# A change to a kernel

A Trainium2 kernel in raw Bass. Each change is traced through the code before it is run; then its result is given, and at the end why.

## The inputs

From the reference program:

~~~python
kernel_name = 'mk_gps_d1_gnn_r32_6e814c'
~~~

The reference program's inputs, by name, type and shape:

~~~text
x: float32 [3125, 256]
src: int32 [50000]
dst: int32 [50000]
L0_gnn_W: float32 [8, 256, 256]
L0_gnn_att_src: float32 [8, 256]
L0_gnn_att_dst: float32 [8, 256]
L0_gnn_bias_gat: float32 [8, 256]
L0_gnn_gate_weights: float32 [8]
L0_gnn_ln_gamma: float32 [256]
L0_gnn_ln_beta: float32 [256]
L0_gnn_Wo: float32 [256, 256]
L0_gnn_bo: float32 [256]
L0_mix_w_norm1: float32 [256]
L0_mix_w_qkv: float32 [256, 768]
L0_mix_w_out: float32 [256, 256]
L0_mix_b_out: float32 [256]
L0_mix_w_norm2: float32 [256]
L0_ffn_gate_w: float32 [256, 16]
L0_ffn_gate_b: float32 [16]
L0_ffn_w1: float32 [16, 256, 512]
L0_ffn_b1: float32 [16, 512]
L0_ffn_w2: float32 [16, 512, 256]
L0_ffn_b2: float32 [16, 256]
L0_ffn_gamma: float32 [256]
L0_ffn_beta: float32 [256]
~~~

## The kernel

This version passes the check below. Parts that the changes do not touch are left out, as marked.

~~~python
from contextlib import ExitStack
import concourse.bass as bass
from concourse import mybir
P = 128
N, D, H = 3125, 256, 8
KD = D // P
NT = -(-N // P)
NP = NT * P
LAST = N - (NT - 1) * P
NE = 50000
CHUNKS = -(-NE // P)
DW = P // H
WINDOWS = -(-N // DW)
STEPS = CHUNKS + WINDOWS - 1
G, HG = 16, 8
GROUPS = -(-STEPS // G)
SJ = -(-(GROUPS * G) // P)
SP_ = SJ * P
# ... lines 19 to 26 stand in the diff
HD = D // QH
E, F, FK = 16, 512, 512 // P
TILES = 2 * NP // P + E
SLOTS = TILES * P
PART = NP + P
REC = 2 * E + 4
LN_EPS, RMS_EPS, ATT_EPS = 1e-5, 1e-6, 1e-6
# ... lines 34 to 37 left out
AX = mybir.AxisListType
ds = bass.ds
class Count:
    def __init__(self, sem, n=1, base=0):
        self.sem, self.n, self.base = sem, n, base
# ... lines 43 to 48 left out
def wait(eng, count, t, k=None):
    v = count.at(t, k)
    if not isinstance(v, int) or v > 0:
        eng.wait_ge(count.sem, v)
def pipeline(eng, n, stages, U=2, extra=2, between=None):
# ... lines 54 to 57 left out
        for lag, stage in stages:
# ... lines 59 to 69 left out
        for lag, stage in stages:
# ... lines 71 to 73 left out
def tile(T, t, lo, hi):
    return T[:, t, lo:hi] if isinstance(t, int) else T[:, ds(t, 1), lo:hi].rearrange("p t f -> p (t f)")
def col(T, t, n=1):
    return T[:, t * n:t * n + n] if isinstance(t, int) else T[:, ds(t * n, n)]
def row(T, t):
    return T[t * P:(t + 1) * P, :] if isinstance(t, int) else T[ds(t * P, P), :]
def at_row(ap):
    return bass.IndirectOffsetOnAxis(ap=ap, axis=0)
class Line:
    def __init__(self, sem):
        self.sem, self.n = sem, 0
    def on(self, eng):
        self.eng = eng
        return self
    def do(self, ins):
        ins.then_inc(self.sem, 1)
        self.n += 1
        self.eng.wait_ge(self.sem, self.n)
class Loads:
    def __init__(self, sem):
        self.sem, self.n = sem, 0
    def expect(self, n):
        self.n += n
    def wait(self, eng, but=0):
        eng.wait_ge(self.sem, 16 * (self.n - but))
def build(nc, a, out):
    with ExitStack() as top:
        def dram(name, shape, dt=F32):
            return nc.dram_tensor(name, shape, dt, kind="Internal").ap()
        def sb(name, shape, dt=F32, ctx=top):
            return ctx.enter_context(nc.sbuf_tensor(name, shape, dt))
        def ps(ctx, name, shape=(P, 512)):
            return ctx.enter_context(nc.psum_tensor(name, list(shape), F32))
        def sem(name):
            return top.enter_context(nc.semaphore(name))
        node_rows = dram("node_rows", (NP, RW))
# ... lines 110 to 112 left out
        agg_rows = dram("agg_rows", (GROUPS * G, P, D))
        cst = sb("cst", [P, 4 * P + 16 + SJ + 2 * NT + 1 + HG * H + 2 * E + 2 * P + G + 1])
        ident, tri, ones, same_win = (cst[:, i * P:(i + 1) * P] for i in range(4))
# ... lines 116 to 127 left out
        eps = sb("eps", [P, 3])
# ... lines 129 to 133 left out
        qT = both_y.rearrange("p (k n) -> p k n", k=KD)
        y_all = both_y.rearrange("p (t f) -> p t f", f=D)
        node_ctx = ExitStack()
        xna = sb("xna", [P, NT, RW], ctx=node_ctx)
        ad = sb("ad", [P, NT, H], ctx=node_ctx)
        kvd = sb("kvd", [P, KD, P + 4], ctx=node_ctx)
        gw = sb("gw", [P, H], ctx=node_ctx)
# ... lines 141 to 146 stand in the diff
        s_gate = sem("s_gate")
        edge_ctx = ExitStack()
        srcT = sb("srcT", [P, CHUNKS], U32, edge_ctx)
        step_tab = sb("step_tab", [1, SP_ // G, TAB], I32, edge_ctx)
        free_at = sb("free_at", [1, FETCHES], I32, edge_ctx)
# ... lines 152 to 224 left out
                    def store(t, c, r):
                        wait(sp, a_sb, t)
                        sp.sem_inc(s_gate, 1)
                        wait(sp, copied, t)
                        sp.sem_inc(s_gate, 1)
                        sp.dma_start(row(node_rows, t), tile(xna, t, 0, RW)).then_inc(moves.sem, 16)
# ... lines 231 to 468 left out
        ad_step = dram("ad_step", (SP_, P))
        MW = HG * (H + 1)
        top_rows = dram("top_rows", (GROUPS * G, DW * MW + H + 1))
        with ExitStack() as ctx:
            gad = sb("gad", [P, SJ, P], ctx=ctx)
# ... lines 474 to 480 stand in the diff
            eqT = sb("eqT", [P, V2, 2, P], ctx=ctx)
            adb = sb("adb", [P, V2, 3 * P], ctx=ctx)
# ... lines 483 to 486 left out
            after = sb("after", [P, P], ctx=ctx)
# ... lines 488 to 499 left out
            acc = sb("acc", [P, V3, HG, D + 2], ctx=ctx)
# ... lines 501 to 507 left out
            o1 += SJ * DW + SP_
            mall, resetT = flat[:, o1:o1 + SP_], flat[:, o1 + SP_:o1 + 2 * SP_]
            mdT = flat[:, o1 + 2 * SP_:o1 + 4 * SP_].rearrange("p (j d i h) -> p j d i h", d=DW, i=2, h=H)
            pM, pS, pC = ps(ctx, "pM"), ps(ctx, "pS"), ps(ctx, "pC")
            pO = [ps(ctx, f"pO{i}") for i in range(PB)]
# ... lines 513 to 524 stand in the diff
            masks, eqT_ps, eqT_sb = qkv_ps.then(NT, 2), normed.then(NT), copied.then(NT)
            z_ps, z_low, z_sb, stat = elu_e.then(NT), Count(sem("z_low")), v_sb.then(NT), Count(sem("stat"), 9)
            lm_in, chain_ps, share, rs_ps = qk_sb.then(NT), a_sb.then(NT, 2), Count(sem("share"), 2), kv_done.then(NT)
            turned, p_in, tl_in = Count(sem("turned"), 2), Count(sem("p_in")), qT_ps.then(NT)
            td_in_ps, td_in = Count(sem("td_in_ps")), qT_sb.then(NT)
            pw_in, prod, acced, den_in = Count(sem("pw_in"), 2), Count(sem("prod"), G), Count(sem("acced"), G), Count(sem("den_in"))
            md_ps, md_sb = Count(sem("md_ps")), Count(sem("md_sb"))
            UPTO, CHAIN, AFTER, CARRY, TOP, LESS, SCALE, KEEP, LASTS = range(1, 10)
            def groups(stages):
                for tau in range(GROUPS + max(lag for lag, _ in stages)):
# ... lines 535 to 562 stand in the diff
                    dve.memset(dall[:, :], 0.0)
                    dve.memset(adb[:, :, :], 0.0)
                    line.do(dve.memset(co[:, 0:1], -BIG))
                    consts.wait(dve)
                    for k in range(KD):
                        ins = dve.tensor_scalar(betaR[:, k, :], ones, gam[:, 1, k:k + 1], None, ALU.mult)
# ... lines 569 to 627 left out
                        def stage(g):
                            wait(dve, p_in, g)
                            wait(dve, prod, g - 1, (i + 1) * HG)
                            s = slice(i * HG, (i + 1) * HG)
                            dve.tensor_tensor(pw[:, i, :, :].rearrange("p s (d h) -> p s d h", h=H), pexp[:, g % V2, s, :].unsqueeze(2).to_broadcast([P, HG, DW, H]),
                                              eq[:, g % V3, s, :].unsqueeze(3).to_broadcast([P, HG, DW, H]), ALU.mult).then_inc(pw_in.sem, 1)
                        return stage
                    def accumulate(s):
                        def stage(g):
# ... lines 637 to 641 left out
                            if n:
                                dve.wait_ge(acced.sem, n)
                            if s == 0:
                                wait(dve, stat, g, KEEP)
                            before = acc[:, k % V3, s % HG - 1, 0:D + 1] if s % HG else acc[:, (k - 1) % V3, HG - 1, 0:D + 1]
                            dve.scalar_tensor_tensor(out=acc[:, k % V3, s % HG, 0:D + 1], in0=before, scalar=rsc[:, g % V2, s:s + 1],
# ... lines 648 to 655 stand in the diff
                    dve.tensor_tensor(mm_.rearrange("p j (d h) -> p j d h", h=H), ml[:, :, :, 0:H], has.unsqueeze(3).to_broadcast([P, SJ, DW, H]), ALU.add).then_inc(md_sb.sem, 1)
                    line.do(dve.tensor_tensor(resetT, keepT, firstT[:, :], ALU.add))
                    line.do(dve.tensor_scalar(resetT, resetT, -1.0, BIG, ALU.add, ALU.mult))
                    wait(dve, md_ps, 0)
                    for j in range(2):
                        s = slice(j * 4 * P, min((j + 1) * 4 * P, SP_))
                        before = mall[:, 4 * P - 1:4 * P] if j else -BIG
                        ins = dve.tensor_tensor_scan(mall[:, s], resetT[:, s], pO[j][:, 0:s.stop - s.start], before, ALU.add, ALU.max)
# ... lines 664 to 674 left out
                def _(act):
# ... lines 676 to 707 left out
                    def last_flags(g):
                        wait(act, td_in_ps, g - V2)
                        act.activation(topl[:, g % V2, :, H], steps_of(lastT, g), ACT.Copy).then_inc(tl_in.sem, 1)
                    def copy_top(g):
# ... lines 712 to 714 left out
                        act.activation(topd[:, g % V2, :, :], td_ps.rearrange("p (i c) -> p i c", i=2), ACT.Copy).then_inc(td_in.sem, 1)
                    def keep_den(i):
                        def stage(g):
                            k = 2 * g + i
# ... lines 719 to 725 stand in the diff
                    for k in range(KD):
                        mm = pe.matmul(pO[0][:, 0:D], betaR[:, k, :], WoT[:, k, :], start=(k == 0), stop=(k == KD - 1))
                    mm.then_inc(cw_ps, 1)
                    pe.wait_ge(v_cw, 2)
                    def eq_turn(g):
# ... lines 731 to 735 left out
                    def scores(g):
# ... lines 737 to 767 left out
                    def product(lo, hi):
                        def stage(g):
                            for s in range(lo, hi):
                                n = g * G + s
                                if s % 4 == 0:
                                    at[:] = nc.values_load_multi_w_load_instructions(step_tab[0:1, g, s:s + 4], engines=(mybir.EngineType.PE,), min_val=0, max_val=RING - 1,
                                                                                  skip_runtime_bounds_check_because="a chunk's slot")[1]
                                    if s % HG == 0:
                                        wait(pe, pw_in, g, s // HG + 1)
                                        pe.sem_inc(s_gate, 1)
                                if n >= PB:
                                    pe.wait_ge(acced.sem, n - PB + 1)
                                    pe.sem_inc(s_gate, 1)
# ... lines 781 to 788 stand in the diff
                        mm = pe.transpose(pO[j // 4][:, j % 4 * P:(j % 4 + 1) * P], mm_[:, j, :], ident)
                    mm.then_inc(md_ps.sem, 1)
                    for i in (1, 0):
                        wait(pe, md_sb, 1 - i) if i == 0 else wait(pe, den_in, 2 * GROUPS - 1)
# ... lines 793 to 796 left out
                def _(sp):
                    sp.wait_ge(s_gad, 16 * SJ)
                    sp.dma_start(ad_step.rearrange("(j p) n -> p j n", p=P), gad[:, :, :]).then_inc(moves.sem, 16)
                    moves.wait(sp, 1)
                    sp.dma_start(adsd[:, :, :], ad_step.rearrange("(g s) (d h) -> (s d) g h", s=HG, h=H)).then_inc(moves.sem, 16)
                    sp.dma_start(bg[:, :, :], a["bias_gat"].partition_broadcast(P)).then_inc(consts.sem, 16)
                    sp.dma_start(WoT[:, :, :], a["WoT"].rearrange("(k p) n -> p k n", p=P)).then_inc(consts.sem, 16)
# ... lines 804 to 823 stand in the diff
                    for j in range(SJ):
# ... lines 825 to 831 stand in the diff
                    moves.wait(sp)
        edge_ctx.close()
        W = sb("W_again", [P, KD, H, D], ctx=node_ctx)
# ... lines 835 to 993 stand in the diff
            own = sb("own", [P, 2, H, D], ctx=ctx)
            aT = sb("aT", [P, 2, H * KD, P], ctx=ctx)
# ... lines 996 to 1013 left out
            pA = [ps(ctx, f"pa{i}") for i in range(4)]
            pW, pG, pX, pY = ps(ctx, "pW_"), ps(ctx, "pG_"), ps(ctx, "pX_"), ps(ctx, "pY_")
            consts.expect(3)
            s_AG, s_xo = [sem(f"s_AG{c}") for c in range(2)], [sem(f"s_xo{c}") for c in range(2)]
            lr_in, own_in, agg_in, aT_ps = Count(sem("lr_in")), Count(sem("own_in")), Count(sem("agg_in")), Count(sem("aT_ps"), 4)
# ... lines 1019 to 1024 stand in the diff
                return [Count(sem(name + "_sum")), Count(sem(name + "_mom"), 2), Count(sem(name + "_std")), Count(sem(name + "_inv")), Count(sem(name + "_out"))]
            r_sum, r_mom, r_std, r_inv, r_out = r_norm = norm_counts("res")
            y_sum, y_mom, y_std, y_inv, y_out = y_norm = norm_counts("y")
            with nc.Block() as block:
                @block.sync
                def _(sp):
                    sp.dma_start(betb[:, :], a["ffn_beta"].partition_broadcast(P)).then_inc(consts.sem, 16)
                    sp.dma_start(gtw[:, :, :], a["ffn_gate_w"].rearrange("(k p) n -> p k n", p=P)).then_inc(consts.sem, 16)
                    sp.dma_start(gtb[:, :], a["ffn_gate_b"].partition_broadcast(P)).then_inc(consts.sem, 16)
# ... lines 1034 to 1040 stand in the diff
                def _(pool):
                    def gather(t, c, r):
                        wait(pool, agg_in, t - 2)
                        pool.sem_inc(s_gate, 1)
                        pool.tensor_copy(lr[:, c:c + 1], col(last_row, t)).then_inc(lr_in.sem, 1)
                        wait(pool, lr_in, t)
                        pool.sem_inc(s_gate, 1)
                        pool.indirect_dma_start(AG[:, c, :, :].rearrange("p h f -> p (h f)"), None,
                                                agg_rows.rearrange("s (d h) f -> (s d) (h f)", h=H), at_row(lr[:, c:c + 1])).then_inc(s_AG[c], 16)
# ... lines 1050 to 1055 stand in the diff
                        wait(pool, y_sum, t)
                        if not isinstance(r, int) or r > 0:
                            pool.wait_ge(s_xo[c], r * 16)
                        pool.tensor_tensor(xo[:, c, :], tile(x2, t, 0, D), betb[:, :], ALU.add).then_inc(xo_in.sem, 1)
                    def move_y(t, c, r):
# ... lines 1061 to 1063 left out
                        pool.sem_inc(s_gate, 1)
                        pool.tensor_copy(ysc[:, c, :], tile(y_all, t, 0, D)).then_inc(y_moved.sem, 1)
                    def scatter(t, c, r):
                        wait(pool, placed, t)
                        wait(pool, y_moved, t)
# ... lines 1069 to 1075 stand in the diff
                def _(act):
                    def own_rows(t, c, r):
# ... lines 1078 to 1080 left out
                        for h in range(H):
                            ins = act.activation(own[:, c, h, :], tile(xna, t, 0, D), ACT.Copy, scale=al[:, 1, t, h:h + 1] if isinstance(t, int) else al[:, 1, ds(t, 1), h:h + 1].rearrange("p t h -> p (t h)"))
# ... lines 1083 to 1089 left out
                        def stage(t, c, r):
                            wait(act, counts[1], t)
                            act.activation(st[:, c, i, 7:8], st[:, c, i, 7:8], ACT.Sqrt, bias=eps[:, 0:1]).then_inc(counts[2].sem, 1)
# ... lines 1093 to 1165 left out
                def _(dve):
# ... lines 1167 to 1182 left out
                    def residual(t, c, r):
                        wait(dve, w_ps, t)
                        wait(dve, xg_in, t)
# ... lines 1186 to 1191 stand in the diff
                    def stats(i, counts):
                        def stage(t, c, r):
                            wait(dve, counts[0], t)
                            dve.sem_inc(s_gate, 1)
                            dve.bn_stats(st[:, c, i, 0:6], source(i, t, c)).then_inc(counts[1].sem, 1)
                        return stage
                    def moments(i, counts):
                        def stage(t, c, r):
                            wait(dve, counts[1], t, 1)
                            dve.sem_inc(s_gate, 1)
                            dve.bn_aggr(st[:, c, i, 6:8], st[:, c, i, 0:6]).then_inc(counts[1].sem, 1)
                        return stage
                    def inverse(i, counts):
                        def stage(t, c, r):
                            wait(dve, counts[2], t)
                            dve.reciprocal(st[:, c, i, 7:8], st[:, c, i, 7:8]).then_inc(counts[3].sem, 1)
# ... lines 1208 to 1266 left out
                    T, L = [(7, top(i)) for i in range(10)], [(8, place(i)) for i in range(5)]
# ... lines 1268 to 1283 left out
        T = sb("T", [P, NT, 2, E], ctx=experts_ctx)
# ... lines 1285 to 1310 left out
                def _(sp):
                    sp.dma_start(jn[:, :], a["tile_no"][:, :]).then_inc(consts.sem, 16)
                    sp.dma_start(b1[:, :, :], a["ffn_b1"][:, :, :]).then_inc(consts.sem, 16)
                    load_weights(sp, 0)
                    clear(sp, 0)
                    sp.dma_start(b2[:, :, :], a["ffn_b2"].partition_broadcast(P)).then_inc(b2_in, 16)
                    moves.wait(sp)
                @block.scalar
                def _(act):
                    clear(act, 1)
# ... lines 1321 to 1344 left out
                def _(pool):
                    pool.memset(zero[:, :], 0.0).then_inc(zero_in, 1)
# ... lines 1347 to 1399 left out
                    def turn(j, c, r):
                        pe.wait_ge(s_xe[c % S3], (nth(c, r, S3) + 1) * 16)
                        wait(pe, xeT_sb, j - 2)
                        for k in range(KD):
                            mm = pe.transpose(pX[c % 2][:, k * P:(k + 1) * P], xe[:, c % S3, k * P:(k + 1) * P], ident)
                        mm.then_inc(xeT_ps.sem, 1)
# ... lines 1406 to 1455 left out
                def _(pool):
                    def store(j, c, r):
                        wait(pool, ye_sb, j)
                        pool.sem_inc(s_gate, 1)
                        pool.dma_start(row(ys_rows, j), ye[:, c % 2, :]).then_inc(s_ye[c % 2], 16)
                    pipeline(pool, TILES, [(0, store)], U, S3)
                    for c in range(2):
                        pool.wait_ge(s_ye[c], 16 * (TILES // 2))
# ... lines 1464 to 1481 left out
                def _(pool):
                    for t in range(NT):
                        wait(pool, v_in, t - U)
                        for k in range(2):
                            pool.indirect_dma_start(g[:, t % U, k, :], None, ys_rows[:, :], at_row(slot[:, k, t:t + 1])).then_inc(s_g[t % U], 16)
                @block.scalar
                def _(act):
                    def std(t, c, r):
                        wait(act, v_mom, t)
                        act.activation(sf[:, c, 7:8], sf[:, c, 7:8], ACT.Sqrt, bias=eps[:, 0:1]).then_inc(v_sd.sem, 1)
                    pipeline(act, NT, [(0, std)], U, U)
# ... lines 1493 to 1515 left out
                    def scaled(t, c, r):
                        if not isinstance(t, int) or t >= 2:
                            dve.wait_ge(s_out[c % 2], nth(c, r) * 16)
                        wait(dve, v_mom, t)
                        dve.scalar_tensor_tensor(out=o[:, c % 2, :], in0=v[:, c, :], scalar=sf[:, c, 6:7], in1=gb[:, :], op0=ALU.subtract, op1=ALU.mult).then_inc(o_in.sem, 1)
# ... lines 1521 to 1532 left out
                    def store(t, c, r):
                        wait(sp, o_in, t)
                        sp.dma_start(row(out, t), o[:, c % 2, :]).then_inc(s_out[c % 2], 16)
# ... lines 1536 to 1581 left out
~~~

## The check

Each version is built for the chip and then run in the instruction-level simulator with its race detector on. The run must end, and the outputs must be finite and agree with the reference within bounds. A version can fail by a data race, a semaphore race, a deadlock, NaN or inf, wrong values, a read of memory that it has not written, or a refusal by the build. The simulator fills memory that was never written with NaN and refuses most reads of bytes that still belong to an earlier tile.

## Change 1, to the kernel above

~~~diff
--- before.py
+++ after.py
@@ -19,8 +19,10 @@
 ONE, AS = D, D + 1
 RW = 272
 DST_PAD = 4080
-RING, FETCH = 48, 4
+RING, FETCH = 40, 4
 FETCHES = -(-CHUNKS // FETCH)
+PARTS = 4
+HP = HG // PARTS
 TAB = 20
 BIG = 1e30
 QH = 8
@@ -141,6 +143,7 @@
         WoT = sb("WoT", [P, KD, D], ctx=node_ctx)
         gwb = sb("gwb", [P, D], ctx=node_ctx)
         bob = sb("bob", [P, D], ctx=node_ctx)
+        ms = sb("ms", [P, NT], ctx=node_ctx)
         v_chain = Line(sem("v_chain"))
         consts = Loads(sem("consts_loaded"))
         moves = Loads(sem("sp_moved"))
@@ -474,7 +477,7 @@
             adsd = sb("adsd", [P, SP_ // HG, H], ctx=ctx)
             s_gad = sem("s_gad")
             moves.expect(2)
-            V2, V3, PB = 2, 3, 5
+            V2, V3, PB = 2, 3, 4
             rows = sb("rows", [P, RING, RW], ctx=ctx)
             asb = sb("asb", [P, V2, G, H], ctx=ctx)
             eq = sb("eq", [P, V3, G, DW], ctx=ctx)
@@ -513,12 +516,23 @@
             eq_ps, z_ps_ = pM[:, 0:2 * P], pM[:, 2 * P:3 * P]
             ex_ps, tl_ps, td_ps = pS[:, 0:P], pS[:, P:2 * P], pS[:, 2 * P:2 * P + 2 * MW]
             rs_ps_, last_ps, car_ps = (pC[:, i * G:(i + 1) * G] for i in range(3))
-            banks = pO + [pM]
+            pX = ps(ctx, "pMix")
+            banks = pO + [pM, pX]
+            mix_rows = dram("mix_rows", (NP, D))
+            wo, mbo = sb("wo", [P, KD, D], ctx=ctx), sb("mix_bo", [1, D], ctx=ctx)
+            rz = sb("rz", [P, 2 * QH], ctx=ctx)
+            on = sb("on", [P, D], ctx=ctx)
+            onT = sb("onT", [P, KD, P], ctx=ctx)
+            sq = sb("sq", [P, D], ctx=ctx)
+            hx = sb("hx", [P, 2, D], ctx=ctx)
+            s_x2 = [sem(f"s_x2{c}") for c in range(2)]
+            num_ps, on_sb, onT_ps, onT_sb, h_ps = Count(sem("num_ps")), Count(sem("on_sb"), 3), Count(sem("onT_ps")), Count(sem("onT_sb")), Count(sem("h_ps"))
+            rms, mixed = Count(sem("rms")), Count(sem("mixed"))
             gam = sb("gam", [P, 2, KD], ctx=ctx)
             betaR = sb("betaR", [P, KD, P], ctx=ctx)
             v_cw, cw_ps = sem("v_cw"), sem("cw_ps")
-            consts.expect(5)
-            s_rows = [sem(f"s_rows{c}") for c in range(2)]
+            consts.expect(7)
+            s_rows = [sem(f"s_rows{c}") for c in range(4)]
             s_flg, s_top = [sem(f"s_flg{c}") for c in range(V2)], sem("s_top")
             s_agg = [sem(f"s_agg{c}") for c in range(V3)]
             fetched, as_in = sem("fetched"), Count(sem("as_in"))
@@ -535,28 +549,30 @@
                     for lag, stage in stages:
                         if 0 <= tau - lag < GROUPS:
                             stage(tau - lag)
+            def node_tile(stage):
+                return lambda t: stage(t) if t < NT else None
             def steps_of(T, g, n=1):
                 return T[:, g * G:(g + n) * G]
             def turns_of(k):
-                return 16 * (k // V3)
+                return PARTS * 16 * (k // V3)
             with nc.Block() as block:
                 @block.gpsimd
                 def _(pool):
                     for j in range(SJ):
                         pool.indirect_dma_start(gad[:, j, :], None, ad_rows.rearrange("(w d) h -> w (d h)", d=DW), at_row(rowc[:, 1, j:j + 1])).then_inc(s_gad, 16)
-                    def landed(q):
-                        pool.wait_ge(s_rows[q % len(s_rows)], 16 * FETCH * (q // len(s_rows)) + 16 * len(range(q * FETCH, min((q + 1) * FETCH, CHUNKS))))
-                        pool.sem_inc(fetched, len(range(q * FETCH, min((q + 1) * FETCH, CHUNKS))))
-                    for q in range(FETCHES):
-                        if q * FETCH >= RING:
-                            steps = pool.value_load(free_at[0:1, q:q + 1], min_val=1, max_val=GROUPS * G)
+                    def landed(k):
+                        pool.wait_ge(s_rows[k % len(s_rows)], 16 * (k // len(s_rows) + 1))
+                        pool.sem_inc(fetched, 1)
+                    for k in range(CHUNKS):
+                        if k >= len(s_rows):
+                            landed(k - len(s_rows))
+                        if k >= RING and k % FETCH == 0:
+                            steps = pool.value_load(free_at[0:1, k // FETCH:k // FETCH + 1], min_val=1, max_val=GROUPS * G)
                             pool.wait_ge(prod.sem, steps)
                             pool.sem_inc(s_gate, 1)
-                        for k in range(q * FETCH, min((q + 1) * FETCH, CHUNKS)):
-                            pool.indirect_dma_start(rows[:, k % RING, :], None, node_rows[:, :], at_row(srcT[:, k:k + 1])).then_inc(s_rows[q % len(s_rows)], 16)
-                        if q:
-                            landed(q - 1)
-                    landed(FETCHES - 1)
+                        pool.indirect_dma_start(rows[:, k % RING, :], None, node_rows[:, :], at_row(srcT[:, k:k + 1])).then_inc(s_rows[k % len(s_rows)], 16)
+                    for k in range(CHUNKS - len(s_rows), CHUNKS):
+                        landed(k)
                 @block.vector
                 def _(dve):
                     line = v_chain.on(dve)
@@ -648,8 +664,24 @@
                                                      in1=pO[n % PB][:, 0:D + 1], op0=ALU.mult, op1=ALU.add).then_inc(acced.sem, 1)
                         return 2, stage
                     add = [accumulate(s) for s in range(G)]
+                    z_of = pX[:, 0:KD * (P + 4)].rearrange("p (g n) -> p g n", g=KD)
+                    @node_tile
+                    def z_sum(t):
+                        wait(dve, num_ps, t)
+                        dve.tensor_scalar(rz[:, 0:QH].rearrange("p (g b) -> p g b", g=KD), z_of[:, :, P:P + 4], ATT_EPS, None, ALU.add).then_inc(on_sb.sem, 1)
+                    @node_tile
+                    def z_inverse(t):
+                        wait(dve, on_sb, t, 1)
+                        dve.reciprocal(rz[:, QH:2 * QH], rz[:, 0:QH]).then_inc(on_sb.sem, 1)
+                    @node_tile
+                    def divide(t):
+                        wait(dve, on_sb, t, 2)
+                        for g in range(KD):
+                            ins = dve.tensor_tensor(on[:, g * P:(g + 1) * P].rearrange("p (b m) -> p b m", m=HD), z_of[:, g, 0:P].rearrange("p (b m) -> p b m", m=HD),
+                                                    rz[:, QH + g * 4:QH + g * 4 + 4].unsqueeze(2).to_broadcast([P, 4, HD]), ALU.mult)
+                        ins.then_inc(on_sb.sem, 1)
                     groups([(2, spread(0)), (2, spread(1)), add[0], add[1], (1, leaky), (1, max_upto), add[2], add[3], (1, max_chain), (1, max_after), add[4], add[5],
-                            (1, max_carry), add[6], (1, max_top), (1, max_less), add[7], (0, mask_eq), add[8], (0, mask_ad), add[9], (1, old_scale), add[10],
+                            (1, max_carry), add[6], (1, max_top), (1, max_less), add[7], (0, z_sum), (0, mask_eq), (0, z_inverse), add[8], (0, divide), (0, mask_ad), add[9], (1, old_scale), add[10],
                             (1, old_keep), add[11], (1, top_lasts), *add[12:]])
                     dve.wait_ge(s_top, 16 * (GROUPS + SJ))
                     line.do(dve.tensor_scalar(has[:, :, :], ml[:, :, :, H], -1.0, BIG, ALU.add, ALU.mult))
@@ -719,7 +751,22 @@
                             wait(act, acced, g, (i + 1) * HG)
                             act.activation(dall[:, k * HG:(k + 1) * HG], acc[:, k % V3, :, D], ACT.Copy).then_inc(den_in.sem, 1)
                         return stage
-                    groups([(1, fifth), (1, last_flags), (1, last_max), (3, keep_den(0)), (3, keep_den(1)), (1, shrink), (1, exps), (0, copy_eq), (1, copy_top), (0, copy_as)])
+                    @node_tile
+                    def copy_on(t):
+                        wait(act, onT_ps, t)
+                        act.activation(onT[:, :, :], pX[:, 0:D].rearrange("p (k f) -> p k f", k=KD), ACT.Copy).then_inc(onT_sb.sem, 1)
+                    @node_tile
+                    def mean_square(t):
+                        wait(act, h_ps, t)
+                        wait(act, rms, t - 1)
+                        act.activation(sq[:, :], pX[:, 0:D], ACT.Square, scale=D ** -0.5, accum_out=ms[:, t:t + 1]).then_inc(rms.sem, 1)
+                    @node_tile
+                    def copy_h(t):
+                        if t >= 2:
+                            act.wait_ge(s_x2[t % 2], 16 * (t // 2))
+                        act.activation(hx[:, t % 2, :], pX[:, 0:D], ACT.Copy).then_inc(mixed.sem, 1)
+                    groups([(1, mean_square), (1, copy_h), (1, fifth), (1, last_flags), (1, last_max), (3, keep_den(0)), (3, keep_den(1)), (1, shrink), (1, exps), (0, copy_eq),
+                            (1, copy_top), (0, copy_on), (0, copy_as)])
                 @block.tensor
                 def _(pe):
                     pe.wait_ge(v_cw, 1)
@@ -781,8 +828,28 @@
                                 pe.matmul(pO[n % PB][:, 0:D + 1], pw[:, s // HG, s % HG, :], rows[:, ds(at[s % 4], 1), 0:D + 1].rearrange("p c f -> p (c f)"),
                                           start=True, stop=True).then_inc(prod.sem, 1)
                         return 2, stage
-                    groups([product(0, 2), (1, scores), product(2, 5), (1, last_heads), product(5, 7), (1, carries), product(7, 9), (1, turn_back), (0, eq_turn), product(9, 12),
-                            (1, shares), product(12, 14), (1, tops), product(14, 16)])
+                    consts.wait(pe)
+                    @node_tile
+                    def num(t):
+                        wait(pe, mixed, t - 1)
+                        for g in range(KD):
+                            mm = pe.matmul(pX[:, g * (P + 4):(g + 1) * (P + 4)], qT[:, g, t * P:(t + 1) * P], kvd[:, g, :], start=True, stop=True)
+                        mm.then_inc(num_ps.sem, 1)
+                    @node_tile
+                    def turn(t):
+                        wait(pe, on_sb, t)
+                        for k in range(KD):
+                            mm = pe.transpose(pX[:, k * P:(k + 1) * P], on[:, k * P:(k + 1) * P], ident)
+                        mm.then_inc(onT_ps.sem, 1)
+                    @node_tile
+                    def out_proj(t):
+                        wait(pe, onT_sb, t)
+                        for k in range(KD):
+                            pe.matmul(pX[:, 0:D], onT[:, k, :], wo[:, k, :], start=(k == 0), stop=False)
+                        pe.matmul(pX[:, 0:D], ones[0:1, :], mbo[0:1, :], start=False, stop=False)
+                        pe.matmul(pX[:, 0:D], ident, tile(xna, t, 0, D), start=False, stop=True).then_inc(h_ps.sem, 1)
+                    groups([(1, out_proj), product(0, 2), (1, scores), product(2, 5), (1, last_heads), (0, num), product(5, 7), (1, carries), product(7, 9), (1, turn_back), (0, eq_turn),
+                            product(9, 12), (1, shares), product(12, 14), (1, tops), (0, turn), product(14, 16)])
                     wait(pe, md_sb, 0)
                     wait(pe, acced, GROUPS - 1)
                     for j in range(SJ):
@@ -804,20 +871,30 @@
                     sp.dma_start(gam[:, 0, :], a["ln_gamma"][:, :]).then_inc(consts.sem, 16)
                     sp.dma_start(gam[:, 1, :], a["ln_beta"][:, :]).then_inc(consts.sem, 16)
                     sp.dma_start(bob[:, :], a["bo"].partition_broadcast(P)).then_inc(consts.sem, 16)
+                    sp.dma_start(wo[:, :, :], a["mix_w_out"].rearrange("(k p) n -> p k n", p=P)).then_inc(consts.sem, 16)
+                    sp.dma_start(mbo[:, :], a["mix_b_out"].partition_broadcast(1)).then_inc(consts.sem, 16)
+                    @node_tile
+                    def store_x2(t):
+                        wait(sp, mixed, t)
+                        sp.dma_start(row(mix_rows, t), hx[:, t % 2, :]).then_inc(s_x2[t % 2], 16)
                     def load_flags(g):
                         wait(sp, stat, g - V2, TOP)
                         sp.dma_start(flg[:, g % V2, :], flag_rows[g * G * H:(g + 1) * G * H, :]).then_inc(s_flg[g % V2], 16)
                     def store(i):
                         def stage(g):
                             k = 2 * g + i
-                            wait(sp, acced, g, (i + 1) * HG)
-                            sp.dma_start(agg_rows[k * HG:(k + 1) * HG, :, :].rearrange("s p f -> p s f"), acc[:, k % V3, :, 0:D]).then_inc(s_agg[k % V3], 16)
+                            for q in range(PARTS):
+                                wait(sp, acced, g, i * HG + (q + 1) * HP)
+                                sp.dma_start(agg_rows[k * HG + q * HP:k * HG + (q + 1) * HP, :, :].rearrange("s p f -> p s f"),
+                                             acc[:, k % V3, q * HP:(q + 1) * HP, 0:D]).then_inc(s_agg[k % V3], 16)
                         return stage
                     def store_top(g):
                         wait(sp, td_in, g)
                         by_half = top_rows.rearrange("(t s) w -> t (s w)", s=HG)[2 * g:2 * g + 2, 0:P * MW]
                         sp.dma_start(by_half.rearrange("i (p c) -> p i c", c=MW), topd[:, g % V2, :, :]).then_inc(s_top, 16)
-                    groups([(0, load_flags), (2, store(0)), (1, store_top), (2, store(1))])
+                    groups([(0, load_flags), (1, store_x2), (2, store(0)), (1, store_top), (2, store(1))])
+                    for c in range(2):
+                        sp.wait_ge(s_x2[c], 16 * len(range(c, NT, 2)))
                     tops = top_rows[:, 0:DW * MW].rearrange("n (d c) -> n d c", c=MW)[:, :, 0:H + 1]
                     sp.wait_ge(s_top, 16 * GROUPS)
                     wait(sp, prod, GROUPS - 1)
@@ -825,7 +902,7 @@
                         n = min(P, GROUPS * G - j * P)
                         sp.dma_start(ml[0:n, j, :, :], tops[j * P:j * P + n, :, :]).then_inc(s_top, 16)
                     for c in range(V3):
-                        sp.wait_ge(s_agg[c], 16 * len(range(c, 2 * GROUPS, V3)))
+                        sp.wait_ge(s_agg[c], PARTS * 16 * len(range(c, 2 * GROUPS, V3)))
                     wait(sp, md_sb, 3)
                     moves.expect(1)
                     sp.dma_start(md_rows.rearrange("(j p d) m -> p j (d m)", p=P, d=DW), mdT.rearrange("p j d i h -> p j (d i h)")).then_inc(moves.sem, 16)
@@ -835,159 +912,67 @@
         x2 = sb("x2", [P, NT, D], ctx=node_ctx)
         al = sb("al", [P, 2, NT, H], ctx=node_ctx)
         with ExitStack() as ctx:
-            U = 4
-            qs = sb("qs", [P, U, KD, P], ctx=ctx)
-            xt = sb("xt", [P, U, D], ctx=ctx)
-            wo = sb("wo", [P, KD, D], ctx=ctx)
-            bo_, wn2 = sb("mix_bo", [P, D], ctx=ctx), sb("wn2", [P, D], ctx=ctx)
-            rz = sb("rz", [P, 2, 2 * QH], ctx=ctx)
-            on = sb("on", [P, 2, D], ctx=ctx)
-            onT = sb("onT", [P, 2, KD, P], ctx=ctx)
-            nb = sb("nb", [P, 2, D], ctx=ctx)
-            hh = sb("hh", [P, 2, D], ctx=ctx)
-            sq = sb("sq", [P, D], ctx=ctx)
-            hw = sb("hw", [P, 2, D], ctx=ctx)
-            ms = sb("ms", [P, 2, 2], ctx=ctx)
             mdw = sb("mdw", [P, 2, DW * 2 * H], ctx=ctx)
+            HX = 5
+            hxs = sb("hxs", [P, NT, D], ctx=ctx)
+            wn2, hw = sb("wn2", [P, D], ctx=ctx), sb("hw", [P, 2, D], ctx=ctx)
+            s_hx, rms_in = [sem(f"s_hx{c}") for c in range(NT // HX)], sem("rms_in")
+            consts.expect(1)
             mdg = sb("mdg", [P, NT, 2, H], ctx=ctx)
             es = sb("es", [P, 4, NT, H], ctx=ctx)
             md_win = dram("md_win", (2 * P * DW, 2 * H))
-            pN = [ps(ctx, f"pN{c}") for c in range(2)]
-            pT = [ps(ctx, f"pnT{c}") for c in range(2)]
-            pH = [ps(ctx, f"pH{c}") for c in range(2)]
-            consts.expect(3)
-            s_q, s_xt = [sem(f"s_q{c}") for c in range(U)], [sem(f"s_xt{c}") for c in range(U)]
-            num_ps, on_sb, onT_ps, onT_sb, h_ps = Count(sem("num_ps")), Count(sem("on_sb"), 3), Count(sem("onT_ps")), Count(sem("onT_sb")), Count(sem("h_ps"))
-            h_sb, rms, hw_in, mixed = Count(sem("h_sb")), Count(sem("rms"), 2), Count(sem("hw_in")), Count(sem("mixed"), 3)
-            nb_in, xt_in = Count(sem("nb_in")), Count(sem("xt_in"))
             s_mdw, al_in, al_ex = sem("s_mdw"), sem("al_in"), sem("al_ex")
             with nc.Block() as block:
                 @block.sync
                 def _(sp):
-                    sp.dma_start(wo[:, :, :], a["mix_w_out"].rearrange("(k p) n -> p k n", p=P)).then_inc(consts.sem, 16)
-                    sp.dma_start(bo_[:, :], a["mix_b_out"].partition_broadcast(P)).then_inc(consts.sem, 16)
-                    sp.dma_start(wn2[:, :], a["mix_w_norm2"].partition_broadcast(P)).then_inc(consts.sem, 16)
                     for k in range(KD):
                         sp.dma_start(W[:, k, :, :], a["W"][:, k * P:(k + 1) * P, :].rearrange("h p d -> p h d")).then_inc(moves.sem, 16)
                     moves.expect(KD)
-                    def load_q(t, c, r):
-                        wait(sp, num_ps, t - U)
-                        sp.dma_start(qs[:, c, :, :], qT[:, :, t * P:(t + 1) * P] if isinstance(t, int) else qT[:, :, ds(t * P, P)]).then_inc(s_q[c], 16)
-                    def load_x(t, c, r):
-                        wait(sp, mixed, t - U)
-                        sp.dma_start(xt[:, c, :], row(a["x"], t)).then_inc(s_xt[c], 16)
-                    def by_node():
-                        sp.wait_ge(s_mdw, 32)
-                        sp.dma_start(md_win.rearrange("(j p d) m -> p j (d m)", p=P, d=DW), mdw[:, :, :]).then_inc(moves.sem, 16)
-                        moves.expect(1)
-                        moves.wait(sp)
-                        sp.dma_start(mdg[:, :, :, :], md_win[0:NP, :].rearrange("(t p) (i h) -> p t i h", p=P, h=H)).then_inc(moves.sem, 16)
-                        moves.expect(1)
-                    pipeline(sp, NT, [(0, load_q), (2, load_x)], U, U, by_node)
+                    sp.wait_ge(s_mdw, 32)
+                    sp.dma_start(md_win.rearrange("(j p d) m -> p j (d m)", p=P, d=DW), mdw[:, :, :]).then_inc(moves.sem, 16)
+                    moves.expect(1)
+                    moves.wait(sp)
+                    sp.dma_start(mdg[:, :, :, :], md_win[0:NP, :].rearrange("(t p) (i h) -> p t i h", p=P, h=H)).then_inc(moves.sem, 16)
+                    moves.expect(1)
                 @block.gpsimd
                 def _(pool):
                     for j in range(2):
                         pool.indirect_dma_start(mdw[:, j, :], None, md_rows.rearrange("(s d) m -> s (d m)", d=DW), at_row(last_step[:, j:j + 1])).then_inc(s_mdw, 16)
-                    consts.wait(pool)
-                    def biased(t, c, r):
-                        wait(pool, h_sb, t - 2)
-                        pool.tensor_tensor(nb[:, c % 2, :], tile(xna, t, 0, D), bo_[:, :], ALU.add).then_inc(nb_in.sem, 1)
-                    def with_bias(t, c, r):
-                        pool.wait_ge(s_xt[c], (r + 1) * 16)
-                        pool.tensor_tensor(xt[:, c, :], xt[:, c, :], bob[:, :], ALU.add).then_inc(xt_in.sem, 1)
-                    def scaled(t, c, r):
-                        wait(pool, h_sb, t)
-                        wait(pool, mixed, t - 2)
-                        pool.tensor_tensor(hw[:, c % 2, :], hh[:, c % 2, :], wn2[:, :], ALU.mult).then_inc(hw_in.sem, 1)
-                    pipeline(pool, NT, [(1, biased), (2, scaled), (2, with_bias)], U, U)
-                @block.tensor
-                def _(pe):
-                    consts.wait(pe)
-                    def num(t, c, r):
-                        pe.wait_ge(s_q[c], (r + 1) * 16)
-                        wait(pe, on_sb, t - 2)
-                        for g in range(KD):
-                            mm = pe.matmul(pN[c % 2][:, g * (P + 4):(g + 1) * (P + 4)], qs[:, c, g, :], kvd[:, g, :], start=True, stop=True)
-                        mm.then_inc(num_ps.sem, 1)
-                    def turn(t, c, r):
-                        wait(pe, on_sb, t)
-                        wait(pe, onT_sb, t - 2)
-                        for k in range(KD):
-                            mm = pe.transpose(pT[c % 2][:, k * P:(k + 1) * P], on[:, c % 2, k * P:(k + 1) * P], ident)
-                        mm.then_inc(onT_ps.sem, 1)
-                    def out_proj(t, c, r):
-                        wait(pe, onT_sb, t)
-                        wait(pe, h_sb, t - 2)
-                        for k in range(KD):
-                            mm = pe.matmul(pH[c % 2][:, 0:D], onT[:, c % 2, k, :], wo[:, k, :], start=(k == 0), stop=(k == KD - 1))
-                        mm.then_inc(h_ps.sem, 1)
-                    pipeline(pe, NT, [(0, num), (2, out_proj), (1, turn)], U, U)
                 @block.scalar
                 def _(act):
-                    def copy_t(t, c, r):
-                        wait(act, onT_ps, t)
-                        wait(act, h_ps, t - 2)
-                        act.activation(onT[:, c % 2, :, :], pT[c % 2][:, 0:D].rearrange("p (k f) -> p k f", k=KD), ACT.Copy).then_inc(onT_sb.sem, 1)
-                    def rms_of(t, c, r):
-                        wait(act, h_sb, t)
-                        wait(act, mixed, t - 2)
-                        wait(act, rms, t - 1)
-                        act.activation(sq[:, :], hh[:, c % 2, :], ACT.Square, accum_out=ms[:, c % 2, 0:1]).then_inc(rms.sem, 1)
-                        wait(act, rms, t, 1)
-                        act.activation(ms[:, c % 2, 1:2], ms[:, c % 2, 0:1], ACT.Sqrt, scale=1.0 / D, bias=eps[:, 1:2]).then_inc(rms.sem, 1)
-                    def weigh_loops():
-                        act.wait_ge(al_in, 1)
-                        act.activation(es[:, 2:4, :, :], es[:, 2:4, :, :], ACT.Exp).then_inc(al_ex, 1)
-                    pipeline(act, NT, [(2, rms_of), (1, copy_t)], U, U + 1, weigh_loops)
+                    act.dma_start(wn2[:, :], a["mix_w_norm2"].partition_broadcast(P)).then_inc(consts.sem, 16)
+                    for c in range(NT // HX):
+                        act.dma_start(hxs[:, c * HX:(c + 1) * HX, :], mix_rows[c * HX * P:(c + 1) * HX * P, :].rearrange("(t p) f -> p t f", p=P)).then_inc(s_hx[c], 16)
+                    act.activation(ms[:, :], ms[:, :], ACT.Sqrt, bias=eps[:, 1:2]).then_inc(rms_in, 1)
+                    act.wait_ge(al_in, 1)
+                    act.activation(es[:, 2:4, :, :], es[:, 2:4, :, :], ACT.Exp).then_inc(al_ex, 1)
                 @block.vector
                 def _(dve):
-                    z_of = lambda c: pN[c % 2][:, 0:KD * (P + 4)].rearrange("p (g n) -> p g n", g=KD)
-                    def z_sum(t, c, r):
-                        wait(dve, num_ps, t)
-                        wait(dve, onT_ps, t - 2)
-                        dve.tensor_scalar(rz[:, c % 2, 0:QH].rearrange("p (g b) -> p g b", g=KD), z_of(c)[:, :, P:P + 4], ATT_EPS, None, ALU.add).then_inc(on_sb.sem, 1)
-                    def z_inverse(t, c, r):
-                        wait(dve, on_sb, t, 1)
-                        dve.reciprocal(rz[:, c % 2, QH:2 * QH], rz[:, c % 2, 0:QH]).then_inc(on_sb.sem, 1)
-                    def divide(t, c, r):
-                        wait(dve, on_sb, t, 2)
-                        for g in range(KD):
-                            ins = dve.tensor_tensor(on[:, c % 2, g * P:(g + 1) * P].rearrange("p (b m) -> p b m", m=HD), z_of(c)[:, g, 0:P].rearrange("p (b m) -> p b m", m=HD),
-                                                    rz[:, c % 2, QH + g * 4:QH + g * 4 + 4].unsqueeze(2).to_broadcast([P, 4, HD]), ALU.mult)
-                        ins.then_inc(on_sb.sem, 1)
-                    def residual(t, c, r):
-                        wait(dve, h_ps, t)
-                        wait(dve, nb_in, t)
-                        wait(dve, hw_in, t - 2)
-                        wait(dve, rms, t - 2)
-                        dve.tensor_tensor(hh[:, c % 2, :], pH[c % 2][:, 0:D], nb[:, c % 2, :], ALU.add).then_inc(h_sb.sem, 1)
-                    def rms_inverse(t, c, r):
-                        wait(dve, rms, t)
-                        dve.reciprocal(ms[:, c % 2, 1:2], ms[:, c % 2, 1:2]).then_inc(mixed.sem, 1)
-                    def normed_sum(t, c, r):
-                        wait(dve, mixed, t, 1)
-                        wait(dve, hw_in, t)
-                        dve.scalar_tensor_tensor(out=hw[:, c % 2, :], in0=hw[:, c % 2, :], scalar=ms[:, c % 2, 1:2], in1=hh[:, c % 2, :], op0=ALU.mult, op1=ALU.add).then_inc(mixed.sem, 1)
-                    def with_x(t, c, r):
-                        wait(dve, mixed, t, 2)
-                        wait(dve, xt_in, t)
-                        dve.tensor_tensor(tile(x2, t, 0, D), hw[:, c % 2, :], xt[:, c, :], ALU.add).then_inc(mixed.sem, 1)
-                    def loops():
-                        line = v_chain.on(dve)
-                        moves.wait(dve)
-                        line.do(dve.tensor_tensor(es[:, 0, :, :], xna[:, :, AS:AS + H], ad[:, :, :], ALU.add))
-                        line.do(dve.scalar_tensor_tensor(out=es[:, 0, :, :], in0=es[:, 0, :, :], scalar=0.2, in1=es[:, 0, :, :], op0=ALU.mult, op1=ALU.max))
-                        line.do(dve.tensor_tensor(es[:, 1, :, :], es[:, 0, :, :], mdg[:, :, 0, :], ALU.max))
-                        dve.tensor_tensor(es[:, 2, :, :], mdg[:, :, 0, :], es[:, 1, :, :], ALU.subtract)
-                        dve.tensor_tensor(es[:, 3, :, :], es[:, 0, :, :], es[:, 1, :, :], ALU.subtract).then_inc(al_in, 1)
-                        dve.wait_ge(al_ex, 1)
-                        line.do(dve.tensor_tensor(es[:, 0, :, :], es[:, 2, :, :], mdg[:, :, 1, :], ALU.mult))
-                        line.do(dve.tensor_tensor(es[:, 0, :, :], es[:, 0, :, :], es[:, 3, :, :], ALU.add))
-                        line.do(dve.reciprocal(es[:, 1, :, :], es[:, 0, :, :]))
-                        line.do(dve.tensor_tensor(es[:, 1, :, :], es[:, 1, :, :], gw[:, :].unsqueeze(1).to_broadcast([P, NT, H]), ALU.mult))
-                        for i in range(2):
-                            line.do(dve.tensor_tensor(al[:, i, :, :], es[:, 1, :, :], es[:, 2 + i, :, :], ALU.mult))
-                    pipeline(dve, NT, [(0, z_sum), (4, rms_inverse), (0, z_inverse), (4, normed_sum), (0, divide), (4, with_x), (2, residual)], U, U, loops)
+                    line = v_chain.on(dve)
+                    dve.wait_ge(rms_in, 1)
+                    line.do(dve.reciprocal(ms[:, :], ms[:, :]))
+                    consts.wait(dve)
+                    def joined(lo, hi):
+                        for t in range(lo, hi):
+                            if t % HX == 0:
+                                dve.wait_ge(s_hx[t // HX], 16)
+                            line.do(dve.scalar_tensor_tensor(out=hw[:, t % 2, :], in0=hxs[:, t, :], scalar=ms[:, t:t + 1], in1=wn2[:, :], op0=ALU.mult, op1=ALU.mult))
+                            dve.tensor_tensor(tile(x2, t, 0, D), hxs[:, t, :], hw[:, t % 2, :], ALU.add)
+                    joined(0, 15)
+                    moves.wait(dve)
+                    line.do(dve.tensor_tensor(es[:, 0, :, :], xna[:, :, AS:AS + H], ad[:, :, :], ALU.add))
+                    line.do(dve.scalar_tensor_tensor(out=es[:, 0, :, :], in0=es[:, 0, :, :], scalar=0.2, in1=es[:, 0, :, :], op0=ALU.mult, op1=ALU.max))
+                    line.do(dve.tensor_tensor(es[:, 1, :, :], es[:, 0, :, :], mdg[:, :, 0, :], ALU.max))
+                    dve.tensor_tensor(es[:, 2, :, :], mdg[:, :, 0, :], es[:, 1, :, :], ALU.subtract)
+                    dve.tensor_tensor(es[:, 3, :, :], es[:, 0, :, :], es[:, 1, :, :], ALU.subtract).then_inc(al_in, 1)
+                    dve.wait_ge(al_ex, 1)
+                    line.do(dve.tensor_tensor(es[:, 0, :, :], es[:, 2, :, :], mdg[:, :, 1, :], ALU.mult))
+                    line.do(dve.tensor_tensor(es[:, 0, :, :], es[:, 0, :, :], es[:, 3, :, :], ALU.add))
+                    line.do(dve.reciprocal(es[:, 1, :, :], es[:, 0, :, :]))
+                    line.do(dve.tensor_tensor(es[:, 1, :, :], es[:, 1, :, :], gw[:, :].unsqueeze(1).to_broadcast([P, NT, H]), ALU.mult))
+                    for i in range(2):
+                        line.do(dve.tensor_tensor(al[:, i, :, :], es[:, 1, :, :], es[:, 2 + i, :, :], ALU.mult))
+                    joined(15, NT)
         with ExitStack() as ctx:
             lr = sb("lr", [P, 2], U32, ctx)
             AG = sb("AG", [P, 2, H, D], ctx=ctx)
@@ -1019,6 +1004,8 @@
             aT_a, aT_v, w_ps = Count(sem("aT_a"), 2), Count(sem("aT_v"), 2), Count(sem("w_ps"))
             nT_ps, nT_sb, g_ps, yT_ps, yT_sb = (Count(sem(n)) for n in ("nT_ps", "nT_sb", "g_ps", "yT_ps", "yT_sb"))
             s_scat = [sem(f"s_scat{c}") for c in range(2)]
+            xt = sb("xt", [P, 2, D], ctx=ctx)
+            s_xt, x_sum = [sem(f"s_xt{c}") for c in range(2)], Count(sem("x_sum"), 2)
             picked, rank_ps, placed, pick_kept, y_moved = Count(sem("picked"), 10), Count(sem("rank_ps")), Count(sem("placed"), 5), Count(sem("pick_kept")), Count(sem("y_moved"))
             lg_ps, lg_in, xg_in, xo_in, y_kept = (Count(sem(n)) for n in ("lg_ps", "lg_in", "xg_in", "xo_in", "y_kept"))
             def norm_counts(name):
@@ -1034,7 +1021,10 @@
                     def store(t, c, r):
                         wait(sp, xo_in, t)
                         sp.dma_start(row(x2_rows, t), xo[:, c, :]).then_inc(s_xo[c], 16)
-                    pipeline(sp, NT, [(0, store)])
+                    def load_x(t, c, r):
+                        wait(sp, x_sum, t - 2)
+                        sp.dma_start(xt[:, c, :], row(a["x"], t)).then_inc(s_xt[c], 16)
+                    pipeline(sp, NT, [(0, load_x), (2, store)])
                     for c in range(2):
                         sp.wait_ge(s_xo[c], 16 * len(range(c, NT, 2)))
                 @block.gpsimd
@@ -1050,6 +1040,12 @@
                     def with_bias(t, c, r):
                         wait(pool, r_sum, t - 2)
                         pool.tensor_tensor(xg[:, c, :], tile(xna, t, 0, D), gwb[:, :], ALU.add).then_inc(xg_in.sem, 1)
+                    def with_x(t, c, r):
+                        pool.wait_ge(s_xt[c], (r + 1) * 16)
+                        pool.tensor_tensor(xt[:, c, :], xt[:, c, :], bob[:, :], ALU.add).then_inc(x_sum.sem, 1)
+                        wait(pool, x_sum, t, 1)
+                        pool.sem_inc(s_gate, 1)
+                        pool.tensor_tensor(tile(x2, t, 0, D), tile(x2, t, 0, D), xt[:, c, :], ALU.add).then_inc(x_sum.sem, 1)
                     def with_beta(t, c, r):
                         if isinstance(t, int) and t == 0:
                             consts.wait(pool)
@@ -1069,7 +1065,7 @@
                         pool.sem_inc(s_gate, 1)
                         for k in range(2):
                             pool.indirect_dma_start(xs_rows[:, :], at_row(slot_x[:, c, k:k + 1]), ysc[:, c, :], None).then_inc(s_scat[c], 16)
-                    pipeline(pool, NT, [(0, gather), (3, with_bias), (6, with_beta), (7, move_y), (8, scatter)])
+                    pipeline(pool, NT, [(0, gather), (2, with_x), (3, with_bias), (6, with_beta), (7, move_y), (8, scatter)])
                     for c in range(2):
                         pool.wait_ge(s_scat[c], 32 * len(range(c, NT, 2)))
                 @block.scalar
@@ -1186,6 +1182,7 @@
                         wait(dve, nT_ps, t - 2)
                         dve.tensor_tensor(res[:, c, :], pW[:, 0:D], xg[:, c, :], ALU.add).then_inc(r_sum.sem, 1)
                     def node_out(t, c, r):
+                        wait(dve, x_sum, t)
                         wait(dve, g_ps, t)
                         dve.tensor_tensor(tile(x2, t, 0, D), pG[:, 0:D], tile(x2, t, 0, D), ALU.add).then_inc(y_sum.sem, 1)
                     source = lambda i, t, c: tile(x2, t, 0, D) if i else res[:, c, :]
~~~

### Trace

1. Hunks in order.
- Constants: `RING` goes from 48 to 40; `PARTS` = 4 and `HP` = 2 are new.
- `ms` [P, NT] is added to node_ctx.
- `PB` goes from 5 to 4, and `pX` becomes a new PSUM bank. New SBUF in the edge block: `wo`, `mbo`, `rz`, `on`, `onT`, `sq`, `hx`. New semaphores there: `s_x2`, `num_ps`, `on_sb`, `onT_ps`, `onT_sb`, `h_ps`, `rms`, `mixed`, and `s_rows` goes from two to four. Consts go from 5 to 7.
- `turns_of` is scaled by PARTS, and the pool fetch loop now runs per chunk.
- DVE, ACT, PE and SP edge groups gain the mix stages. Agg stores are split in four.
- The mix block loses its pipelines and reads `mix_rows` into `hxs`.
- The last block gains `xt`, `s_xt`, `x_sum`, `load_x` on SP, `with_x` on pool and a wait in `node_out`.

2. Constants by hand: NT = 25, CHUNKS = 391, WINDOWS = 196, STEPS = 586, GROUPS = 37, SJ = 5, SP_ = 640.
PSUM in the edge block was pM, pS, pC and 5 pO = 8 banks. It is now 3 + 4 + `pX` = 8, which fits. `banks` still has six entries.
SBUF in the edge block adds 2048 + 1024 + 64 + 1024 + 1024 + 1024 + 2048 + 100 = 8356 bytes per partition. The ring gives back 8·272·4 = 8704.

3. Fetch loop. Can two DMAs in flight share one semaphore? Chunk k=4 uses `s_rows[0]`, and `landed(0)` waits 16 first. At k=390, `landed(386)` waits 16·97 on sem 2. The tail lands 387..390, so `fetched` ends at 391. Only one DMA is in flight per semaphore.
Can RING = 40 starve? Blocked at k'=multiple of 4, chunks up to k'-4 are announced, and the wait needs chunk k'-37 consumed. `copy_as(g)` needs at most the chunk of step 16g+15, while products reach at least step 16g-16. The two differ by at most 31 chunks, so the oldest live chunk is k'-34 or later. No block. The `free_at` contents are made in lines left out.

4. The `pX` cycle for tile t.
- `num(t)` waits `mixed` t-1 and writes columns 0..263.
- `z_sum` waits `num_ps`, and `divide` ends with on_sb 3(t+1).
- `turn` waits on that, `copy_on` waits `onT_ps`, and `out_proj` waits `onT_sb`.
- `mean_square` waits `h_ps`, and `copy_h` follows on the same FIFO engine and raises `mixed`.

Only one engine touches the bank at a time. In `out_proj` the first matmul has start=True and the other three have start=False, all on the same 256 columns, so the accumulation is one group. The K=1 bias matmul pairs `ones[0:1,:]` with `mbo[0:1,:]`, both on partition 0. Nothing collides here.

5. Is there a new cycle in the edge order? At tau, PE runs out_proj(tau-1) first, needing copy_on(tau-1) from ACT's previous trip. PE num(tau) needs copy_h(tau-1), second on ACT in this trip. DVE z_sum follows add[7], whose product comes after num on PE. PE turn(tau) needs divide, placed before add[9], and by then product 13 has already required add[9]. ACT copy_on(tau) precedes copy_as(tau). Every wait points to earlier work.

6. `hx` reuse: copy_h(2) waits s_x2[0] ≥ 16, and copy_h(24) waits 192, which is twelve stores (0..22). The final waits are 16·13 and 16·12. For the agg stores, k=3 reuses acc slot 0 against turns_of(3) = 64, the four DMAs of k=0. The part waits are 2, 4, 6, 8 within a half. Counts agree.

7. Mix block: `NT // HX` = 5 loads of five tiles, one semaphore each. `ms` is sqrt'ed on ACT, `rms_in` reaches 1, then DVE inverts it. `hw` is awaited through `line.do` before it is read. The mean comes from (h/16)² summed, and the bias `eps[:, 1:2]` is as before. x and `bob` are absent here and come back in `with_x`. SP's md_win store waits s_mdw 32, and mdg waits for that store. This block holds.

8. Last block, SP against pool. SP runs `pipeline(sp, NT, [(0, load_x), (2, store)])`, so its queue is load_x(0); load_x(1); load_x(2), store(0); load_x(3), store(1); and so on.
Pool runs gather at lag 0, `with_x` at 2, with_bias at 3, with_beta at 6, move_y at 7 and scatter at 8. Can SP's store(0) hold back a load that pool needs first? store(0) does `wait(sp, xo_in, t)`, and the only increment printed is the one in `with_beta`, which pool reaches for tile 0 on trip 6.

9. By hand.
- Pool trip 2: with_x(0) waits s_xt[0] ≥ 16, given by load_x(0).
- Trip 3: with_x(1) waits s_xt[1] ≥ 16, given by load_x(1).
- SP's load_x(2) waits x_sum ≥ 2, met on trip 2.
- Trip 4: with_x(2) waits s_xt[0] ≥ 32, given by load_x(2).
- SP now stands at store(0), waiting xo_in ≥ 1.
- Trip 5: with_x(3) has c=1, r=1, so `pool.wait_ge(s_xt[c], (r + 1) * 16)` asks for 32. That needs load_x(3), which is behind store(0) on SP.

Pool cannot reach with_beta(0) on trip 6, and SP cannot pass store(0).

10. Could the hidden body of `pipeline` change this? Its loops read `for lag, stage in stages`, and its unprinted lines choose where the trips are static or dynamic. The old `[(0, store)]` had no load after a store that pool needed. A rotation of the loop does not change per-engine order. Lags must mean trips behind, since move_y at 7 feeds scatter at 8. Each engine waits in its own program order, so no scheduling freedom breaks the cycle. More slots would not help either, because the block is one of queue order.

11. Remaining places. `node_out` waits x_sum for its tile, and tile 0 has that. `with_x` updates x2 in place only after its own first add is awaited. Net semaphores rise by about one; the total cannot be formed.

12. Weighing: nothing before the last block is seen to fail. There the cycle SP store(0) → pool with_beta(0) → pool with_x(3) → SP load_x(3) → SP store(0) is met on every schedule, at tile 3. The run is expected to stop in a deadlock before any output is compared.

Verdict before the run: it deadlocks (chance of passing: 4 in 100).

### Result

The version deadlocked.

~~~text
DeadlockException: Deadlock detected!
simulate(): machine quiescent with 8 timeline(s) still parked — deadlock:
  Core 0: SP waits for PL, PL waits for SP.
  The program has branches, so an instruction said to be still to come may never run.
  Core 0: SP is stuck at I-24595 (DMACopy, kernel.py:1023): xo_in (Sem216) is 0 and must be >= 1. PL I-24756 (TensorTensor, kernel.py:1055) would add 1, but comes 14 instructions after I-24733, where PL is stuck; 12 more instructions would add to it.
  Core 0: PL is stuck at I-24733 (TensorTensor, kernel.py:1045): s_xt1 (Sem206) is 16 and must be >= 32. SP I-24597 (DMACopy, kernel.py:1026) would add 16, but comes 1 instruction after I-24595, where SP is stuck; 1 more instruction would add to it.
  Core 0: PE is stuck at I-25987 (EventSemaphore, just before kernel.py:1126): res_sum (Sem218) is 2 and must be >= 3. DVE I-26787 (TensorTensor, kernel.py:1183) would add 1, but comes 1 instruction after I-26786, where DVE is stuck; 10 more instructions would add to it.
  Core 0: ACT is stuck at I-25280 (Activation, kernel.py:1088): res_mom (Sem219) is 4 and must be >= 6. DVE I-26793 (BNStats, kernel.py:1193) would add 1, but comes 5 instructions after I-26786, where DVE is stuck; 21 more instructions would add to it.
  Core 0: DVE is stuck at I-26786 (EventSemaphore, just before kernel.py:1183): xg_in (Sem215) is 2 and must be >= 3. PL I-24738 (TensorTensor, kernel.py:1042) would add 1, but comes 3 instructions after I-24733, where PL is stuck; 10 more instr
~~~

## Trying a fix

Steps 8 and 9 found it: SP's `store(0)` awaits `xo_in` ≥ 1 while Pool's `with_x(3)` awaits `s_xt1`, 16 against 32, whose `load_x(3)` follows on SP. With Pool's order kept, a repair in SP's queue must issue `load_x(t+4)` before `store(t)`: lag 4.

~~~diff
--- before.py
+++ after.py
@@ -1025,5 +1025,5 @@
                         wait(sp, x_sum, t - 2)
                         sp.dma_start(xt[:, c, :], row(a["x"], t)).then_inc(s_xt[c], 16)
-                    pipeline(sp, NT, [(0, load_x), (2, store)])
+                    pipeline(sp, NT, [(0, load_x), (4, store)])
                     for c in range(2):
                         sp.wait_ge(s_xo[c], 16 * len(range(c, NT, 2)))
~~~

Pool finishes with_x(t+4) before with_beta(t), and SP now queues load_x(t+4) before store(t). That load's own wait is only for with_x(t+2). Pool next needs store(t) for with_beta(t+2), on trip t+8, by which time the store is free to go. Buffers and counts stay as they were, and the lag fits the longer ones already used on Pool. The remaining risk is a race or a wrong value later in the run that the deadlock hid. Chance of passing: 84 in 100.

The patched version passed the check.

The run confirms that lag 4 clears the deadlock and that the outputs pass; the patched version was not run on a chip. The patch cures the fault: both stages keep their waits, and the loads stay early. It gives up only that store(t) now also queues behind load_x(t+3) and load_x(t+4). Pool first depends on store(t) being issued one trip earlier than the try said: with_x(t+5), on trip t+7, needs load_x(t+5), which is queued behind store(t). That store is free by then, because with_beta(t) ran on trip t+6. Lag 3 would not do, since with_x(4) also precedes with_beta(0) (not run). That a lag counts trips rests on the body of `pipeline`, which is partly left out. Moving `load_x` off SP's queue is another place to mend (not run).

## Why change 1 failed

The deciding rule comes from the code: each engine meets its semaphore waits in program order, so a load queued behind a blocked store cannot free the engine that must release that store. The old SP pipeline held only `store`, so no load could queue behind it. A chip would hang too (not run): the Trainium skill's page on debugging hangs names an unsatisfiable set of semaphore waits as a usual cause.

The trace in hindsight. The forecast before the first run was right. Steps 8 and 9 decided it by setting SP's order beside pool's lags, and they hold. Recounted: 97 landings for chunk 386, 8356 bytes against 8704, net one more semaphore.

Step 3 leaned on unprinted `free_at` contents and step 10 on the unprinted body of `pipeline`. The message bears out the order that step 10 assumed for SP. Reaching the last block also shows that the edge and mix blocks ended without deadlock, and the pass of the patched version shows that no fault the check can find lay behind this one. Step 10's remark that more slots would not help holds by the order of trips (not run).

To carry over. When a load is added to an in-order queue that also holds a waiting store, write out the queue's order and check, for each store, that every load the consumer needs before it can release that store is issued ahead of it.
